# A change to a kernel

A Trainium2 kernel in raw Bass. Each change is traced through the code before it is run; then its result is given, and at the end why.

## The inputs

From the reference program:

~~~python
kernel_name = 'mk_gnn_ffn_d1_gnn_r32_0107b0'
~~~

The reference program's inputs, by name, type and shape:

~~~text
x: float32 [625, 256]
src: int32 [20000]
dst: int32 [20000]
L0_gnn_W0: float32 [512, 256]
L0_gnn_b0: float32 [256]
L0_gnn_W1: float32 [512, 256]
L0_gnn_b1: float32 [256]
L0_gnn_W2: float32 [512, 256]
L0_gnn_b2: float32 [256]
L0_gnn_Wf: float32 [1024, 256]
L0_gnn_bf: float32 [256]
L0_ffn_Wg: float32 [256, 8]
L0_ffn_bg: float32 [8]
L0_ffn_W1: float32 [8, 256, 512]
L0_ffn_b1: float32 [8, 512]
L0_ffn_W2: float32 [8, 512, 256]
L0_ffn_b2: float32 [8, 256]
~~~

## The kernel

This version passes the check below. Parts that the changes do not touch are left out, as marked.

~~~python
import concourse.bass as bass
from concourse import mybir
from contextlib import ExitStack
import numpy as np
NODES = 625
EDGES = 20000
D = 256
LEVELS = 3
EXPERTS = 8
HID = 512
EPS = 1e-5
P = 128
NT = -(-NODES // P)
NPAD = NT * P
LAST = NODES - (NT - 1) * P
KC = D // P
HC = HID // P
EP = 125
ET = EDGES // EP
# ... lines 20 to 31 stand in the diff
SLOT_TILES = MAX_TILES + AHEAD
def build(nc, x, src, dst, W, B, Wf, bf, Wg, bg, W1, b1, W2, b2, out):
    f32, f32r = mybir.dt.float32, mybir.dt.float32r
    bf16, i32, i16, u32 = mybir.dt.bfloat16, mybir.dt.int32, mybir.dt.int16, mybir.dt.uint32
    ALU = mybir.AluOpType
    ACT = mybir.ActivationFunctionType
    AX = mybir.AxisListType
    ds = bass.ds
    ys_dram = nc.dram_tensor("ys_rows", [MAX_TILES * P, D], f32, kind="Internal").ap()
    ctx = ExitStack()
    with ctx:
        def sb(name, shape, dt, scope=ctx):
            return scope.enter_context(nc.sbuf_tensor(name, shape, dt))
        def sem(name):
            return ctx.enter_context(nc.semaphore(name))
# ... lines 47 to 52 left out
        ident = sb("ident", [P, P], f32)
        ones_rowf = sb("ones_rowf", [1, P], f32)
        ones_sq = sb("ones_sq", [P, P], f32r)
# ... lines 56 to 62 left out
        newton = sb("newton", [P, NT], f32)
        iota_lo = sb("iota_lo", [P, P], i16)
        gnn = ExitStack()
# ... lines 66 to 84 stand in the diff
        ys_hi = sb("ys_hi", [P, NT, 2 * D], f32r, gnn)
        ys_lo = sb("ys_lo", [P, NT, 2 * D], f32r, gnn)
# ... lines 87 to 111 stand in the diff
        b2_bc = sb("b2_bc", [P, EXPERTS, D], f32, ffn)
        x2 = sb("x2", [P, NT, D], f32, ffn)
        x2_hi = sb("x2_hi", [P, NT, D], f32r, ffn)
        x2_lo = sb("x2_lo", [P, NT, D], f32r, ffn)
        x2_t = sb("x2_t", [P, KC, NPAD], f32, ffn)
# ... lines 117 to 148 left out
        y_back = sb("y_back", [P, NT, 2, D], f32, ffn)
        ffn.close()
        bank = [ctx.enter_context(nc.psum_tensor(f"bank{i}", [P, 512], f32)) for i in range(2)]
        cnt_ps = ctx.enter_context(nc.psum_tensor("cnt_ps", [P, 1024], f32))
        bank += [cnt_ps[:, 0:512], cnt_ps[:, 512:1024]]
        bank += [ctx.enter_context(nc.psum_tensor("bank4", [P, 512], f32))]
        g_ps = [ctx.enter_context(nc.psum_tensor(f"g_ps{i}", [P, 512], f32)) for i in range(3)]
# ... lines 156 to 161 stand in the diff
        ffn_w_in = sem("ffn_w_in")
        ffn_b_in = sem("ffn_b_in")
        consts = sem("consts")
        x_zeroed = sem("x_zeroed")
        pool_chain = sem("pool_chain")
        w_split = sem("w_split")
        b_split = sem("b_split")
# ... lines 169 to 181 stand in the diff
        xn_t_done = sem("xn_t_done")
# ... lines 183 to 194 stand in the diff
        ys_hi_done = sem("ys_hi_done")
        ys_ready = sem("ys_ready")
        z_done = sem("z_done")
# ... lines 198 to 221 left out
        out_stored = sem("out_stored")
        block = ctx.enter_context(nc.Block())
        x_rows = x[0:(NT - 1) * P, :].rearrange("(t p) d -> p t d", p=P)
# ... lines 225 to 242 stand in the diff
            for i, b in enumerate(B + [bf]):
                sp.dma_start(b_rows[i:i + 1, :], b.unsqueeze(0)).then_inc(small_in, 16)
            for l in range(LEVELS + 1):
                if l:
                    sp.wait_ge(w_split, l)
                if l < LEVELS:
                    sp.dma_start(w_stage[:, 0:2, :, :],
                                 W[l].rearrange("(h k p) d -> p h k d", h=2, k=KC)).then_inc(w_in[l], 16)
                sp.dma_start(w_stage[:, 2, :, :],
                             Wf[l * D:(l + 1) * D, :].rearrange("(k p) d -> p k d", k=KC)).then_inc(w_in[l], 16)
            sp.dma_start(wg_sb[:], Wg.rearrange("(k p) e -> p k e", k=KC)).then_inc(ffn_w_in, 16)
            sp.dma_start(bg_row[:], bg.unsqueeze(0)).then_inc(ffn_w_in, 16)
            for e in range(EXPERTS):
                sp.dma_start(w1_sb[:, e, :, :], W1[e].rearrange("(k p) h -> p k h", k=KC)).then_inc(ffn_w_in, 16)
                sp.dma_start(w2_sb[:, e, :, :], W2[e].rearrange("(k p) d -> p k d", k=HC)).then_inc(ffn_w_in, 16)
# ... lines 258 to 260 left out
            sp.wait_ge(x1_ready, NT)
            for e in range(EXPERTS):
                sp.dma_start(b1_bc[:, e, :], b1[e].partition_broadcast(P)).then_inc(ffn_b_in, 16)
            sp.dma_start(b2_bc[:], b2.rearrange("e d -> (e d)").partition_broadcast(P)
                         .rearrange("p (e d) -> p e d", e=EXPERTS)).then_inc(ffn_b_in, 16)
            sp.wait_ge(route_ready, 1)
            tiles = sp.value_load(owner_i[0:1, SLOT_TILES:SLOT_TILES + 1], min_val=MIN_TILES, max_val=MAX_TILES)
            sp.wait_ge(rows_filled, 16)
            with sp.Fori(0, tiles) as s:
                sp.wait_ge(y_ready, s + 1)
                sp.dma_start(ys_dram[ds(s * P, P), :], y_sb[:, ds(s, 1), :]).then_inc(y_stored, 16)
            for t in range(NT):
                rows = P if t < NT - 1 else LAST
                sp.wait_ge(out_ready, t + 1)
                sp.dma_start(out[t * P:t * P + rows, :], x1_sb[0:rows, t, :]).then_inc(out_stored, 16)
            sp.wait_ge(out_stored, 16 * NT)
        @block.gpsimd
        def _(pool):
            n = [0]
            def chain(ins):
                n[0] += 1
                ins.then_inc(pool_chain, 1)
                pool.wait_ge(pool_chain, n[0])
            pool.memset(x_sb[:, NT - 1, :], 0.0).then_inc(x_zeroed, 1)
            chain(pool.memset(ident[:], 0.0))
            pool.affine_select(out=ident[:], in_=ident[:], compare_op=ALU.not_equal, fill=1.0, base=0,
# ... lines 287 to 308 stand in the diff
            pool.wait_ge(small_in, 16 * (LEVELS + 1))
            chain(pool.tensor_copy(b_hi[:], b_rows[:]))
            pool.tensor_tensor(b_lo[:], b_rows[:], b_hi[:].bitcast(f32), ALU.subtract).then_inc(b_split, 1)
            def split_weights(l):
                r = l % 2
                pool.wait_ge(w_in[l], 32 if l < LEVELS else 16)
                if l >= 2:
# ... lines 316 to 323 stand in the diff
                pool.wait_ge(pool_chain, n[0])
                for i, part in parts:
                    pool.tensor_tensor(w_lo[:, r, :, i * D:(i + 1) * D], part,
                                       w_hi[:, r, :, i * D:(i + 1) * D].bitcast(f32), ALU.subtract)\
                        .then_inc(pool_chain, 1)
# ... lines 329 to 344 stand in the diff
                      allow_small_or_imprecise_dtypes=True).then_inc(ffn_consts, 1)
            pool.iota(node_id[:], pattern=[[P, NT]], base=0, channel_multiplier=1,
                      allow_small_or_imprecise_dtypes=True).then_inc(ffn_consts, 1)
            pool.iota(iota_s[:], pattern=[[1, SLOT_TILES], [0, EXPERTS]], base=0, channel_multiplier=0,
                      allow_small_or_imprecise_dtypes=True).then_inc(ffn_consts, 1)
            pool.memset(zeros_e[:], 0.0).then_inc(ffn_consts, 1)
            pool.iota(iota_slot[:], pattern=[[P, SLOT_TILES], [1, P]], base=0, channel_multiplier=0,
                      allow_small_or_imprecise_dtypes=True).then_inc(ffn_consts, 1)
# ... lines 353 to 355 left out
            pool.sem_inc(rows_stored, 1)
# ... lines 357 to 365 left out
        def _(act):
            act.wait_ge(var_ready, 1)
            act.activation(std[:], var_eps[:], ACT.Sqrt).then_inc(std_ready, 1)
            for i, (h, c) in enumerate(Z_OUT):
                act.wait_ge(ht_f_done, i + 1)
                a, b = HALVES[h]
                act.copy(ht_hi[:, c, a:b], ht_f[:, c, a:b]).then_inc(ht_hi_done, 1)
            def ys_upper(l, t):
# ... lines 374 to 392 stand in the diff
                        ys_upper(l, t)
                for i, (h, c) in enumerate(Z_OUT):
                    act.wait_ge(ht_f_done, 4 * (l + 1) + i + 1)
                    a, b = HALVES[h]
# ... lines 397 to 404 stand in the diff
                    act.wait_ge(up_done, s)
                act.copy(xt[:], gather_ps()).then_inc(xt_ready, 1)
                if s == 0:
# ... lines 408 to 410 left out
            tiles = act.value_load(owner_i[0:1, SLOT_TILES:SLOT_TILES + 1], min_val=MIN_TILES, max_val=MAX_TILES)
            with act.Fori(0, tiles) as s:
# ... lines 413 to 416 left out
                act.copy(xt[:], gather_ps()).then_inc(xt_ready, 1)
        @block.vector
        def _(dve):
            n = [0]
            def chain(ins):
                n[0] += 1
                ins.then_inc(vec, 1)
                dve.wait_ge(vec, n[0])
            def layer_norm_stats(tile_of, round_):
# ... lines 426 to 431 left out
                dve.tensor_scalar(var_eps[:], mv[:, :, 1], EPS, None, ALU.add).then_inc(var_ready, 1)
# ... lines 433 to 435 left out
                chain(dve.tensor_tensor(newton[:], newton[:], var_eps[:], ALU.mult))
                chain(dve.tensor_scalar(newton[:], newton[:], -0.5, 1.5, ALU.mult, ALU.add))
                chain(dve.tensor_tensor(rstd[:], rstd[:], newton[:], ALU.mult))
            dve.wait_ge(edges_in, 32)
            dve.tensor_single_scalar(hi_nat[:], src_nat[:], 7, ALU.arith_shift_right).then_inc(vec, 1)
            chain_after = dve.tensor_single_scalar(lo_nat[:], src_nat[:], P - 1, ALU.bitwise_and)
# ... lines 442 to 486 stand in the diff
                dve.tensor_scalar(xn[:, t, :], x_sb[:, t, :], mv[:, t, 0:1], rstd[:, t:t + 1],
                                  ALU.subtract, ALU.mult).then_inc(xn_ready, 1)
            def ht_lower(i):
                h, c = Z_OUT[i % 4]
                a, b = HALVES[h]
                dve.wait_ge(ht_hi_done, i + 1)
                dve.tensor_tensor(ht_lo[:, c, a:b], ht_f[:, c, a:b], ht_hi[:, c, a:b].bitcast(f32),
                                  ALU.subtract).then_inc(ht_ready, 1)
            def ys_lower(l, t):
                k = l * NT + t
                dve.wait_ge(ys_hi_done, k + 1)
                dve.tensor_tensor(ys_lo[:, t, :], bank[ys_bank(l, t)][:, :], ys_hi[:, t, :].bitcast(f32),
                                  ALU.subtract).then_inc(ys_ready, 1)
            for i, (h, c) in enumerate(Z_OUT):
                dve.wait_ge(xn_t_done, i + 1)
                a, b = HALVES[h]
# ... lines 503 to 537 stand in the diff
                        ys_lower(l, t)
                for i, (h, c) in enumerate(Z_OUT):
                    a, b = HALVES[h]
                    dve.wait_ge(z_done, 4 * l + i + 1)
                    dve.scalar_tensor_tensor(ht_f[:, c, a:b], bank[i][:, 0:b - a], 0.0, rdeg[:, a:b],
                                             ALU.max, ALU.mult).then_inc(ht_f_done, 1)
                    ht_lower(4 * (l + 1) + i)
            dve.wait_ge(g_done, 1)
            for t in range(NT):
                dve.tensor_tensor(x1_sb[:, t, :], g_tile(t), x_sb[:, t, :], ALU.add).then_inc(x1_ready, 1)
            dve.wait_ge(x1_ready, NT)
            layer_norm_stats(lambda t: x1_sb[:, t, :], 2)
            for t in range(NT):
                dve.tensor_scalar(x2[:, t, :], x1_sb[:, t, :], mv[:, t, 0:1], rstd[:, t:t + 1],
                                  ALU.subtract, ALU.mult).then_inc(x2_ready, 1)
# ... lines 553 to 555 left out
            for i in range(NT):
                dve.wait_ge(x2_t_ps, i + 1)
                dve.tensor_copy(x2_t[:, :, i * P:(i + 1) * P],
                                bank[i % 2][:, 0:D].rearrange("p (k s) -> p k s", k=KC)).then_inc(x2_t_ready, 1)
# ... lines 560 to 570 left out
            for k in range(2):
                last = dve.tensor_tensor(pick[:, k, :, :], iota_e[:], best_f[:, :, k:k + 1].broadcast_to((P, NT, EXPERTS)),
# ... lines 573 to 608 left out
            def add_b1(s):
                e = expert_of(s)
                dve.tensor_tensor(h_pre[:], bank[1][:, :], b1_bc[:, ds(e, 1), :], ALU.add).then_inc(pre_ready, 1)
# ... lines 612 to 615 left out
            for k in range(2):
                last = dve.tensor_tensor(slot_pick[:, k, :, :], pick[:, k, :, :], slot[:], ALU.mult)
# ... lines 618 to 620 left out
            dve.sem_inc(route_ready, 1)
# ... lines 622 to 627 left out
            with dve.Fori(0, tiles) as s:
                dve.wait_ge(t_done, s + 1)
                dve.tensor_copy(h_t[:], bank[2].rearrange("p (k s) -> p k s", k=HC)).then_inc(h_t_ready, 1)
# ... lines 631 to 646 left out
        def _(pe):
            def exact3(out_, lhs, rhs, first, last):
                (lh, ll), (rh, rl) = lhs, rhs
                pe.matmul(out_, lh, rh, start=first, stop=False, skip_group_check=True)
                pe.matmul(out_, lh, rl, start=False, stop=False, skip_group_check=True)
                return pe.matmul(out_, ll, rh, start=False, stop=last, skip_group_check=True)
            pe.wait_ge(consts, 1)
            pe.wait_ge(edge_nat_done, 2)
            for a in range(2):
                for j in range(EH):
# ... lines 657 to 673 stand in the diff
                last.then_inc(xn_t_done, 1)
            def ys_product(l, t):
                r, cols, o = l % 2, slice(t * P, (t + 1) * P), bank[ys_bank(l, t)]
                for k in range(KC):
                    exact3(o[:, :], (ht_hi[:, k, cols], ht_lo[:, k, cols]),
                           (w_hi[:, r, k, 0:2 * D], w_lo[:, r, k, 0:2 * D]), k == 0, False)
                pe.matmul(o[:, D:2 * D], row_pick[:, l, :], b_hi[:], start=False, stop=False,
                          skip_group_check=True)
                pe.matmul(o[:, D:2 * D], row_pick[:, l, :], b_lo[:], start=False, stop=True,
                          skip_group_check=True).then_inc(ys_done, 1)
            def g_product(l, t):
                r, cols = l % 2, slice(t * P, (t + 1) * P)
                for k in range(KC):
                    last = exact3(g_tile(t), (ht_hi[:, k, cols], ht_lo[:, k, cols]),
                                  (w_hi[:, r, k, 2 * D:], w_lo[:, r, k, 2 * D:]), False,
                                  l == LEVELS and k == KC - 1)
                return last
            pe.wait_ge(b_split, 2)
            for t in range(NT):
                pe.matmul(g_tile(t), row_pick[:, LEVELS, :], b_hi[:], start=t % 2 == 0, stop=False,
# ... lines 694 to 738 stand in the diff
                    for t in range(NT):
                        pe.wait_ge(ht_ready, 4 * l + (2 if t < 3 else 4))
# ... lines 741 to 764 stand in the diff
                last = g_product(LEVELS, t)
            last.then_inc(g_done, 1)
# ... lines 767 to 774 left out
            for t in range(NT):
                pe.wait_ge(x2_t_ready, t + 1)
                o = bank[4][:, t * EXPERTS:(t + 1) * EXPERTS]
                for k in range(KC):
                    pe.matmul(o, x2_t[:, k, t * P:(t + 1) * P], wg_sb[:, k, :], start=k == 0, stop=False,
                              skip_group_check=True)
# ... lines 781 to 787 left out
            def gather(s):
                pe.wait_ge(hot_ready, s + 1)
                for k in range(KC):
                    o = bank[0][:, k * P:(k + 1) * P]
                    for t in range(NT):
                        pe.matmul(o, x2_hi[:, t, k * P:(k + 1) * P], hot_slot[:, t, :], start=t == 0, stop=False,
                                  skip_group_check=True)
# ... lines 795 to 841 left out
~~~

## The check

Each version is built for the chip and then run in the instruction-level simulator with its race detector on. The run must end, and the outputs must be finite and agree with the reference within bounds. A version can fail by a data race, a semaphore race, a deadlock, NaN or inf, wrong values, a read of memory that it has not written, or a refusal by the build. The simulator fills memory that was never written with NaN and refuses most reads of bytes that still belong to an earlier tile. The race detector takes semaphore waits and drains, with what follows from them, as order. Queue order serves between TensorE's matmuls and transposes, except in the row-tile case below; on another engine it does not order a compute instruction's write after an earlier compute instruction's read, whatever the distance. It also counts as data races, when nothing orders them, two engines on one PSUM bank and 32-partition quadrant, reads included; two matmuls from different row tiles of one tiling mode into one bank and quadrant; and two Pool instructions in which different Q7 cores both read or both write the same 16 partitions, the cores being counted from each operand's start partition. A wait on an engine's compute instruction covers its earlier compute instructions. Most reads of SBUF or PSUM bytes last written under another tensor's name are refused, padding included.

## Change 1, to the kernel above

~~~diff
--- before.py
+++ after.py
@@ -20,12 +20,17 @@
 EH = 2
 EQ = ET // EH
 assert EP * ET == EDGES and EQ * EH == ET and EQ <= P
-WD = 32
-NW = NPAD // WD
-GROUPS = NT
-WPG = NW // GROUPS
-SHIFT = ET
-RING = 8
+CT = 5
+CHUNKS = ET // CT
+UNROLL = 4
+TURNS = CHUNKS // UNROLL
+WD = 48
+AW = NPAD + WD
+MAX_PASSES = -(-NODES // WD)
+KEY = 1024
+EXACT = 4096
+COVER = EXACT // (CT * EP)
+SEGMENTS = 4
 MAX_TILES = (2 * NODES + EXPERTS * (P - 1)) // P
 MIN_TILES = -(-2 * NODES // P)
 AHEAD = 3
@@ -66,19 +71,15 @@
         w_stage = sb("w_stage", [P, 3, KC, D], f32, gnn)
         w_hi = sb("w_hi", [P, 2, KC, 3 * D], f32r, gnn)
         w_lo = sb("w_lo", [P, 2, KC, 3 * D], f32r, gnn)
-        w_diff = sb("w_diff", [P, KC, D], f32, gnn)
         b_rows = sb("b_rows", [LEVELS + 1, D], f32, gnn)
         b_hi = sb("b_hi", [LEVELS + 1, D], f32r, gnn)
         b_lo = sb("b_lo", [LEVELS + 1, D], f32r, gnn)
         row_pick = sb("row_pick", [LEVELS + 1, LEVELS + 1, P], f32r, gnn)
-        a_f = sb("a_f", [P, NT, P], f32, gnn)
-        a_hi = sb("a_hi", [P, NT, NPAD], f32r, gnn)
-        a_lo = sb("a_lo", [P, NT, NPAD], f32r, gnn)
-        deg = sb("deg", [P, P], f32, gnn)
+        a_f = sb("a_f", [P, NT, AW], f32, gnn)
+        a_hi = sb("a_hi", [P, NT, AW], f32r, gnn)
         rdeg = sb("rdeg", [P, NPAD], f32, gnn)
-        dg_f = sb("dg_f", [P, P], f32, gnn)
+        dg_f = sb("dg_f", [P, NT, P], f32, gnn)
         dg_hi = sb("dg_hi", [P, NT, P], f32r, gnn)
-        dg_lo = sb("dg_lo", [P, NT, P], f32r, gnn)
         ht_f = sb("ht_f", [P, KC, NPAD], f32, gnn)
         ht_hi = sb("ht_hi", [P, KC, NPAD], f32r, gnn)
         ht_lo = sb("ht_lo", [P, KC, NPAD], f32r, gnn)
@@ -87,25 +88,28 @@
         xn = x1_sb
         src_nat = sb("src_nat", [EQ, EH, EP], i32, gnn)
         dst_nat = sb("dst_nat", [EQ, EH, EP], i32, gnn)
+        dst_chunk = sb("dst_chunk", [CHUNKS, CT * EP], i32, gnn)
         hi_nat = sb("hi_nat", [EQ, EH, EP], i32, gnn)
         lo_nat = sb("lo_nat", [EQ, EH, EP], i32, gnn)
         edge_nat = sb("edge_nat", [EQ, 2, EH, EP], f32, gnn)
-        edge_col = sb("edge_col", [EP, 2, ET], f32, gnn)
-        span = sb("span", [EQ, 2, EH], f32, gnn)
-        tile_id = sb("tile_id", [EQ, 2, EH], f32, gnn)
-        win_lo = sb("win_lo", [EQ, EH, NW], f32, gnn)
-        touch_a = sb("touch_a", [EQ, EH, NW], f32, gnn)
-        touch = sb("touch", [EQ, EH, NW], f32, gnn)
-        reach = sb("reach", [EQ, 2, EH, NW], f32, gnn)
-        reach_col = sb("reach_col", [2 * EH * NW, 1], f32, gnn)
-        reach_row = sb("reach_row", [1, 2, EH, NW], f32, gnn)
-        range_row = sb("range_row", [1, 4, NW], f32, gnn)
-        zero_row = sb("zero_row", [1, NW], f32, gnn)
-        range_i = sb("range_i", [1, 3, NW], i32, gnn)
-        iota_key = sb("iota_key", [P, NT, NPAD], i16, gnn)
-        hot_lo = sb("hot_lo", [EP, RING, P], bf16, gnn)
-        hot_key = sb("hot_key", [EP, RING, NT, WD], bf16, gnn)
-        zeros_bf = sb("zeros_bf", [1, NT * WD], bf16, gnn)
+        edge_key = sb("edge_key", [EP, ET], f32, gnn)
+        edge_rel = sb("edge_rel", [EP, 2, ET], f32, gnn)
+        edge_turn = sb("edge_turn", [EP, 2, UNROLL * CT], f32, gnn)
+        span = sb("span", [CHUNKS, 2], f32, gnn)
+        span_diag = sb("span_diag", [CHUNKS, 2, CHUNKS], f32, gnn)
+        span_bc = sb("span_bc", [P, 2, CHUNKS], f32, gnn)
+        width = sb("width", [1, CHUNKS], f32, gnn)
+        widest = sb("widest", [1, 1], f32, gnn)
+        steps = sb("steps", [1, MAX_PASSES], f32, gnn)
+        needed = sb("needed", [1, MAX_PASSES], f32, gnn)
+        covers = sb("covers", [CHUNKS, CHUNKS], f32, gnn)
+        cover_row = sb("cover_row", [1, 2], f32, gnn)
+        meta = sb("meta", [1, 2], f32, gnn)
+        meta_i = sb("meta_i", [1, 2], i32, gnn)
+        base_i = sb("base_i", [1, CHUNKS], i32, gnn)
+        iota_key = sb("iota_key", [P, NT, WD], i16, gnn)
+        hot_lo = sb("hot_lo", [EP, UNROLL * CT, P], bf16, gnn)
+        hot_key = sb("hot_key", [EP, UNROLL * CT, NT, WD], bf16, gnn)
         gnn.close()
         ffn = ExitStack()
         b1_bc = sb("b1_bc", [P, EXPERTS, HID], f32, ffn)
@@ -156,6 +160,7 @@
         def g_tile(t):
             return g_ps[t // 2][:, (t % 2) * D:(t % 2) * D + D]
         edges_in = sem("edges_in")
+        chunks_in = sem("chunks_in")
         x_in = sem("x_in")
         small_in = sem("small_in")
         w_in = [sem(f"w_in{l}") for l in range(LEVELS + 1)]
@@ -169,13 +174,16 @@
         ffn_consts = sem("ffn_consts")
         vec = sem("vec")
         edge_nat_done = sem("edge_nat_done")
-        reach_done = sem("reach_done")
+        span_ready = sem("span_ready")
+        span_ps = sem("span_ps")
+        covers_ready = sem("covers_ready")
+        covers_ps = sem("covers_ps")
         edge_t_done = sem("edge_t_done")
         edge_col_done = sem("edge_col_done")
-        reach_t_done = sem("reach_t_done")
-        reach_col_done = sem("reach_col_done")
-        reach_row_ps = sem("reach_row_ps")
-        ranges_ready = sem("ranges_ready")
+        base_ready = sem("base_ready")
+        a_zeroed = sem("a_zeroed")
+        window_moved = sem("window_moved")
+        pass_begun = sem("pass_begun")
         var_ready = sem("var_ready")
         std_ready = sem("std_ready")
         xn_ready = sem("xn_ready")
@@ -183,12 +191,13 @@
         ht_hi_done = sem("ht_hi_done")
         ht_f_done = sem("ht_f_done")
         ht_ready = sem("ht_ready")
-        pair_ready = sem("pair_ready")
-        pair_free = sem("pair_free")
-        window_done = sem("window_done")
-        window_free = sem("window_free")
-        a_hi_done = sem("a_hi_done")
-        a_lo_done = sem("a_lo_done")
+        turn_ready = sem("turn_ready")
+        hot_chunk = sem("hot_chunk")
+        chunk_free = sem("chunk_free")
+        chunk_done = sem("chunk_done")
+        a_written = sem("a_written")
+        pane_free = sem("pane_free")
+        a_complete = sem("a_complete")
         cnt_done = sem("cnt_done")
         dg_done = sem("dg_done")
         ys_done = sem("ys_done")
@@ -225,18 +234,19 @@
         HALVES = [(0, 3 * P), (3 * P, NPAD)]
         Z_OUT = [(h, c) for h in range(2) for c in range(KC)]
         def ys_bank(l, t):
-            return 4 if l == 0 or t % 2 == 0 else 0
+            return (4, 2, 3)[t % 3] if l == 0 else (4, 0)[t % 2]
+        SEG_TILES = [[0, 1], [2, 3], [4], []]
         def gather_ps():
             return bank[0][:, 0:D].rearrange("p (k s) -> p k s", k=KC)
-        def load_range(eng, w):
-            first = eng.value_load(range_i[0:1, 0, ds(w, 1)], min_val=0, max_val=ET - 1)
-            end = eng.value_load(range_i[0:1, 1, ds(w, 1)], min_val=1, max_val=ET)
-            shift = eng.value_load(range_i[0:1, 2, ds(w, 1)], min_val=1, max_val=SHIFT + NW * ET)
-            return first, end, shift
+        def passes(eng):
+            return eng.value_load(meta_i[0:1, 0:1], min_val=1, max_val=MAX_PASSES)
+        def window_start(eng, c):
+            return eng.value_load(base_i[0:1, ds(c, 1)], min_val=0, max_val=NPAD)
         @block.sync
         def _(sp):
             sp.dma_start(dst_nat[:], dst.rearrange("(j q e) -> q j e", j=EH, e=EP)).then_inc(edges_in, 16)
             sp.dma_start(src_nat[:], src.rearrange("(j q e) -> q j e", j=EH, e=EP)).then_inc(edges_in, 16)
+            sp.dma_start(dst_chunk[:], dst.rearrange("(c e) -> c e", c=CHUNKS)).then_inc(chunks_in, 16)
             sp.wait_ge(x_zeroed, 1)
             sp.dma_start(x_sb[:, 0:NT - 1, :], x_rows).then_inc(x_in, 16)
             sp.dma_start(x_sb[0:LAST, NT - 1, :], x[(NT - 1) * P:NODES, :]).then_inc(x_in, 16)
@@ -287,22 +297,18 @@
                                pattern=[[-1, P]], channel_multiplier=1).then_inc(consts, 1)
             pool.iota(iota_lo[:], pattern=[[1, P]], base=0, channel_multiplier=0,
                       allow_small_or_imprecise_dtypes=True).then_inc(consts, 1)
-            pool.iota(win_lo[:], pattern=[[0, EH], [WD, NW]], base=0, channel_multiplier=0,
+            pool.iota(iota_key[:], pattern=[[KEY, NT], [1, WD]], base=0, channel_multiplier=0,
                       allow_small_or_imprecise_dtypes=True).then_inc(consts, 1)
-            pool.iota(tile_id[:, 0, :], pattern=[[EQ, EH]], base=1, channel_multiplier=1,
+            pool.iota(steps[:], pattern=[[WD, MAX_PASSES]], base=0, channel_multiplier=0,
                       allow_small_or_imprecise_dtypes=True).then_inc(consts, 1)
-            pool.iota(tile_id[:, 1, :], pattern=[[-EQ, EH]], base=ET, channel_multiplier=-1,
-                      allow_small_or_imprecise_dtypes=True).then_inc(consts, 1)
-            pool.iota(iota_key[:], pattern=[[NPAD, NT], [1, NPAD]], base=0, channel_multiplier=0,
-                      allow_small_or_imprecise_dtypes=True).then_inc(consts, 1)
-            pool.memset(zeros_bf[:], 0.0).then_inc(consts, 1)
-            pool.memset(zero_row[:], 0.0).then_inc(consts, 1)
             pool.memset(ones_rowf[:], 1.0).then_inc(consts, 1)
             pool.memset(ones_sq[:].bitcast(f32), 1.0).then_inc(consts, 1)
             pool.memset(ones_bf[:], 1.0).then_inc(consts, 1)
             chain(pool.memset(tri_bf[:], 0.0))
             pool.affine_select(out=tri_bf[:], in_=tri_bf[:], compare_op=ALU.is_ge, fill=1.0, base=0,
                                pattern=[[-1, P]], channel_multiplier=1).then_inc(consts, 1)
+            pool.memset(a_f[:], 0.0).then_inc(a_zeroed, 1)
+            pool.memset(a_hi[:].bitcast(f32), 0.0).then_inc(a_zeroed, 1)
             pool.wait_ge(consts, 1)
             pool.tensor_copy(row_pick[:], ident[0:LEVELS + 1, 0:LEVELS + 1].unsqueeze(2)
                              .broadcast_to((LEVELS + 1, LEVELS + 1, P))).then_inc(b_split, 1)
@@ -316,8 +322,8 @@
                     pool.wait_ge(z_done if l - 2 < LEVELS else g_done, 4 * (l - 1))
                 parts = [(2, w_stage[:, 2, :, :])]
                 if l < LEVELS:
-                    chain(pool.tensor_tensor(w_diff[:], w_stage[:, 0, :, :], w_stage[:, 1, :, :], ALU.subtract))
-                    parts = [(0, w_stage[:, 1, :, :]), (1, w_diff[:]), (2, w_stage[:, 2, :, :])]
+                    chain(pool.tensor_tensor(w_stage[:, 0, :, :], w_stage[:, 0, :, :], w_stage[:, 1, :, :], ALU.subtract))
+                    parts = [(0, w_stage[:, 1, :, :]), (1, w_stage[:, 0, :, :]), (2, w_stage[:, 2, :, :])]
                 for i, part in parts:
                     pool.tensor_copy(w_hi[:, r, :, i * D:(i + 1) * D], part).then_inc(pool_chain, 1)
                     n[0] += 1
@@ -329,16 +335,7 @@
                     n[0] += 1
                 pool.wait_ge(pool_chain, n[0])
                 pool.sem_inc(w_split, 1)
-            def split_group(g):
-                pool.wait_ge(a_hi_done, WPG * (g + 1))
-                pool.tensor_tensor(a_lo[:, :, g * P:(g + 1) * P], a_f[:],
-                                   a_hi[:, :, g * P:(g + 1) * P].bitcast(f32), ALU.subtract).then_inc(a_lo_done, 1)
-            split_weights(0)
-            for g in range(GROUPS):
-                split_group(g)
-                if g == 0:
-                    split_weights(1)
-            for l in range(2, LEVELS + 1):
+            for l in range(LEVELS + 1):
                 split_weights(l)
             pool.wait_ge(x1_ready, NT)
             pool.iota(iota_e[:], pattern=[[0, NT], [1, EXPERTS]], base=0, channel_multiplier=0,
@@ -374,19 +371,32 @@
                 n = l * NT + t
                 act.wait_ge(ys_done, n + 1)
                 act.copy(ys_hi[:, t, :], bank[ys_bank(l, t)][:, :]).then_inc(ys_hi_done, 1)
-            act.sem_inc(window_free, 2)
-            for g in range(GROUPS):
-                if g >= 1:
-                    act.wait_ge(a_lo_done, g)
-                with act.Fori(0, WPG // 2) as i:
-                    for half in range(2):
-                        act.wait_ge(window_done, i * 2 + (g * WPG + half + 1))
-                        pane = bank[half][:, 0:NT * WD].rearrange("p (n w) -> p n w", n=NT)
-                        act.copy(a_f[:, :, ds(i * (2 * WD) + half * WD, WD)], pane)
-                        act.copy(a_hi[:, :, ds(i * (2 * WD) + (g * P + half * WD), WD)], pane)\
-                            .then_inc(a_hi_done, 1)
-                        act.drain().then_inc(window_free, 1)
-                ys_upper(0, g)
+            def write_turn(turn, g):
+                for c in range(UNROLL):
+                    pane = bank[c % 2][:, 0:NT * WD].rearrange("p (n w) -> p n w", n=NT)
+                    start = window_start(act, g * UNROLL + c)
+                    act.wait_ge(chunk_done, turn * UNROLL + (c + 1))
+                    act.copy(a_f[:, :, ds(start, WD)], pane).then_inc(a_written, 1)
+                    act.wait_ge(pane_free, turn * UNROLL + (c + 2))
+                    act.copy(a_hi[:, :, ds(start, WD)], pane).then_inc(pane_free, 1)
+            act.wait_ge(a_zeroed, 2)
+            act.wait_ge(base_ready, 1)
+            act.sem_inc(a_written, 1)
+            act.sem_inc(pane_free, 2)
+            for i in range(SEGMENTS):
+                with act.Fori(i * TURNS // SEGMENTS, (i + 1) * TURNS // SEGMENTS) as g:
+                    write_turn(g, g)
+                if i:
+                    for t in SEG_TILES[i - 1]:
+                        ys_upper(0, t)
+            n_passes = passes(act)
+            with act.If(n_passes > 1):
+                with act.Fori(1, n_passes) as v:
+                    act.wait_ge(base_ready, v + 1)
+                    act.sem_inc(pass_begun, 1)
+                    with act.Fori(0, TURNS) as g:
+                        write_turn(v * TURNS + g, g)
+            act.drain().then_inc(a_complete, 1)
             for l in range(LEVELS):
                 if l:
                     for t in range(NT):
@@ -397,8 +407,6 @@
                     act.copy(ht_hi[:, c, a:b], ht_f[:, c, a:b]).then_inc(ht_hi_done, 1)
             act.wait_ge(var_ready, 2)
             act.activation(std[:], var_eps[:], ACT.Sqrt).then_inc(std_ready, 1)
-            for i in range(KC * NT):
-                pass
             for s in range(2):
                 act.wait_ge(gathered, s + 1)
                 if s:
@@ -442,45 +450,39 @@
             n[0] += 1
             chain(chain_after)
             dve.tensor_copy(edge_nat[:, 0, :, :], lo_nat[:]).then_inc(edge_nat_done, 1)
-            dve.scalar_tensor_tensor(edge_nat[:, 1, :, :], hi_nat[:], float(NPAD), dst_nat[:], ALU.mult, ALU.add)\
+            dve.scalar_tensor_tensor(edge_nat[:, 1, :, :], hi_nat[:], float(KEY), dst_nat[:], ALU.mult, ALU.add)\
                 .then_inc(edge_nat_done, 1)
-            dve.wait_ge(consts, 6)
-            for j in range(EH):
-                dve.tensor_reduce(span[:, 0, j:j + 1], dst_nat[:, j, :], AX.X, ALU.min)
-                last = dve.tensor_reduce(span[:, 1, j:j + 1], dst_nat[:, j, :], AX.X, ALU.max)
-            chain(last)
-            for j in range(EH):
-                last = dve.tensor_scalar(touch_a[:, j, :], win_lo[:, j, :], span[:, 1, j:j + 1], None, ALU.is_le)
-            chain(last)
-            for j in range(EH):
-                dve.tensor_scalar(touch[:, j, :], win_lo[:, j, :], float(WD), span[:, 0, j:j + 1],
-                                  ALU.add, ALU.is_gt).then_inc(vec, 1)
-                n[0] += 1
-            dve.wait_ge(vec, n[0])
-            chain(dve.tensor_tensor(touch[:], touch[:], touch_a[:], ALU.mult))
-            for k in range(2):
-                for j in range(EH):
-                    dve.tensor_scalar(reach[:, k, j, :], touch[:, j, :], tile_id[:, k, j:j + 1], None, ALU.mult)\
-                        .then_inc(reach_done, 1)
+            dve.wait_ge(chunks_in, 16)
+            chain(dve.tensor_reduce(span[:, 0:1], dst_chunk[:], AX.X, ALU.min))
+            chain(dve.tensor_reduce(span[:, 1:2], dst_chunk[:], AX.X, ALU.max))
+            dve.wait_ge(consts, 1)
+            for i in range(2):
+                dve.tensor_scalar(span_diag[:, i, :], ident[0:CHUNKS, 0:CHUNKS], span[:, i:i + 1], None, ALU.mult)\
+                    .then_inc(span_ready, 1)
             dve.wait_ge(edge_t_done, 1)
-            dve.tensor_copy(edge_col[:], bank[0][0:EP, 0:2 * ET].rearrange("p (a t) -> p a t", a=2)).then_inc(edge_col_done, 1)
-            dve.wait_ge(reach_t_done, 1)
-            dve.tensor_reduce(reach_col[:], bank[1][0:2 * EH * NW, 0:EQ], AX.X, ALU.max).then_inc(reach_col_done, 1)
-            dve.wait_ge(reach_row_ps, 1)
-            chain(dve.tensor_copy(reach_row[:], bank[4][0:1, 0:2 * EH * NW]
-                                  .rearrange("p (k j w) -> p k j w", k=2, j=EH)))
-            first, end, shift, count = (range_row[:, i, :] for i in range(4))
-            chain(dve.tensor_tensor(end, reach_row[:, 0, 0, :], reach_row[:, 0, 1, :], ALU.max))
-            chain(dve.tensor_tensor(first, reach_row[:, 1, 0, :], reach_row[:, 1, 1, :], ALU.max))
-            chain(dve.tensor_scalar(first, first, -1.0, float(ET), ALU.mult, ALU.add))
-            chain(dve.tensor_scalar(first, first, float(ET - 1), None, ALU.min))
-            chain(dve.scalar_tensor_tensor(end, first, 1.0, end, ALU.add, ALU.max))
-            chain(dve.tensor_tensor(count, end, first, ALU.subtract))
-            dve.wait_ge(consts, 8)
-            chain(dve.tensor_tensor_scan(shift, count, zero_row[:], 0.0, ALU.add, ALU.add))
-            chain(dve.tensor_tensor(shift, shift, end, ALU.subtract))
-            chain(dve.tensor_scalar(shift, shift, float(SHIFT), None, ALU.add))
-            dve.tensor_copy(range_i[:], range_row[:, 0:3, :]).then_inc(ranges_ready, 1)
+            cols = bank[0][0:EP, 0:2 * ET].rearrange("p (a t) -> p a t", a=2)
+            dve.tensor_copy(edge_rel[:, 0, :], cols[:, 0, :]).then_inc(edge_col_done, 1)
+            dve.tensor_copy(edge_key[:], cols[:, 1, :]).then_inc(edge_col_done, 1)
+            dve.wait_ge(span_ps, 1)
+            chain(dve.tensor_copy(span_bc[:], bank[1][:, 0:2 * CHUNKS].rearrange("p (a c) -> p a c", a=2)))
+            def set_windows():
+                dve.tensor_tensor(edge_rel[:, 1, :].rearrange("p (c i) -> p c i", i=CT),
+                                  edge_key[:].rearrange("p (c i) -> p c i", i=CT),
+                                  span_bc[0:EP, 0, :].unsqueeze(2).broadcast_to((EP, CHUNKS, CT)), ALU.subtract)
+                dve.tensor_copy(base_i[:], span_bc[0:1, 0, :]).then_inc(base_ready, 1)
+            chain(dve.tensor_tensor(width[:], span_bc[0:1, 1, :], span_bc[0:1, 0, :], ALU.subtract))
+            chain(dve.tensor_reduce(widest[:], width[:], AX.X, ALU.max))
+            dve.wait_ge(consts, 4)
+            chain(dve.tensor_scalar(needed[:], steps[:], widest[:], None, ALU.is_le))
+            chain(dve.tensor_reduce(meta[:, 0:1], needed[:], AX.X, ALU.add))
+            chain(dve.tensor_scalar(covers[:], span_bc[0:CHUNKS, 0, :], span[:, 1:2], None, ALU.is_le))
+            dve.scalar_tensor_tensor(covers[:], span_bc[0:CHUNKS, 0, :], span[:, 0:1], covers[:],
+                                     ALU.is_ge, ALU.mult).then_inc(covers_ready, 1)
+            dve.wait_ge(covers_ps, 1)
+            chain(dve.tensor_reduce(cover_row[:, 0:1], bank[1][0:1, 128:128 + CHUNKS], AX.X, ALU.max))
+            chain(dve.tensor_scalar(meta[:, 1:2], cover_row[:, 0:1], float(COVER), None, ALU.is_gt))
+            chain(dve.tensor_copy(meta_i[:], meta[:]))
+            set_windows()
             dve.wait_ge(x_in, 32)
             layer_norm_stats(lambda t: x_sb[:, t, :], 1)
             for t in range(NT):
@@ -503,35 +505,47 @@
                 dve.tensor_copy(ht_f[:, c, a:b], bank[i][:, 0:b - a]).then_inc(ht_f_done, 1)
             for i in range(4):
                 ht_lower(i)
-            def degree(g):
-                cols = slice(g * P, (g + 1) * P)
-                dve.wait_ge(cnt_done, g + 1)
-                dve.tensor_scalar(deg[:], cnt_ps[:, cols], 1.0, None, ALU.max).then_inc(vec, 1)
-                dve.tensor_tensor(dg_f[:], cnt_ps[:, cols], ident[:], ALU.mult).then_inc(vec, 1)
-                n[0] += 2
-                dve.wait_ge(vec, n[0])
-                dve.reciprocal(rdeg[:, cols], deg[:]).then_inc(vec, 1)
-                n[0] += 1
-                chain(dve.tensor_copy(dg_hi[:, g, :], dg_f[:]))
-                chain(dve.tensor_tensor(dg_lo[:, g, :], dg_f[:], dg_hi[:, g, :].bitcast(f32), ALU.subtract))
-                dve.sem_inc(dg_done, 1)
-            dve.wait_ge(ranges_ready, 1)
-            dve.wait_ge(edge_col_done, 1)
-            for g in range(GROUPS):
-                with dve.Fori(g * WPG, (g + 1) * WPG) as w:
-                    first_t, end_t, shift_t = load_range(dve, w)
-                    with dve.Fori(first_t, end_t) as t:
-                        pair = dve.snap(shift_t + t)
-                        place = dve.snap(pair & (RING - 1))
-                        dve.wait_ge(pair_free, pair)
-                        dve.tensor_scalar(hot_lo[:, ds(place, 1), :], iota_lo[0:EP, :], edge_col[:, 0, ds(t, 1)],
-                                          None, ALU.is_equal)
-                        dve.tensor_scalar(hot_key[:, ds(place, 1), :, :], iota_key[0:EP, :, ds(w * WD, WD)],
-                                          edge_col[:, 1, ds(t, 1)], None, ALU.is_equal).then_inc(pair_ready, 1)
-                ys_lower(0, g)
-                if g:
-                    degree(g - 1)
-            degree(GROUPS - 1)
+            def hot_turn(turn, g):
+                dve.tensor_copy(edge_turn[:], edge_rel[:, :, ds(g * (UNROLL * CT), UNROLL * CT)])\
+                    .then_inc(turn_ready, 1)
+                dve.wait_ge(turn_ready, turn + 1)
+                for c in range(UNROLL):
+                    dve.wait_ge(chunk_free, turn * UNROLL + (c + 1))
+                    for i in range(c * CT, (c + 1) * CT):
+                        dve.tensor_scalar(hot_lo[:, i, :], iota_lo[0:EP, :], edge_turn[:, 0, i:i + 1], None,
+                                          ALU.is_equal)
+                        last = dve.tensor_scalar(hot_key[:, i, :, :], iota_key[0:EP], edge_turn[:, 1, i:i + 1],
+                                                 None, ALU.is_equal)
+                    last.then_inc(hot_chunk, 1)
+                dve.wait_ge(hot_chunk, turn * UNROLL + UNROLL)
+            dve.wait_ge(base_ready, 1)
+            dve.wait_ge(edge_col_done, 2)
+            for i in range(SEGMENTS):
+                with dve.Fori(i * TURNS // SEGMENTS, (i + 1) * TURNS // SEGMENTS) as g:
+                    hot_turn(g, g)
+                if i:
+                    for t in SEG_TILES[i - 1]:
+                        ys_lower(0, t)
+            n_passes = passes(dve)
+            with dve.If(n_passes > 1):
+                with dve.Fori(1, n_passes) as v:
+                    dve.wait_ge(a_written, v * CHUNKS + 1)
+                    dve.tensor_scalar(span_bc[:, 0, :], span_bc[:, 0, :], float(WD), float(NPAD),
+                                      ALU.add, ALU.min).then_inc(window_moved, 1)
+                    dve.wait_ge(window_moved, v)
+                    set_windows()
+                    dve.wait_ge(base_ready, v + 1)
+                    dve.sem_inc(pass_begun, 1)
+                    with dve.Fori(0, TURNS) as g:
+                        hot_turn(v * TURNS + g, g)
+            dve.wait_ge(cnt_done, 1)
+            cnt = cnt_ps[:, 0:NPAD]
+            dve.tensor_tensor(dg_f[:], cnt.rearrange("p (t m) -> p t m", t=NT),
+                              ident[:].unsqueeze(1).broadcast_to((P, NT, P)), ALU.mult).then_inc(dg_done, 1)
+            dve.tensor_scalar(rdeg[:], cnt, 1.0, None, ALU.max).then_inc(dg_done, 1)
+            dve.wait_ge(dg_done, 2)
+            dve.tensor_copy(dg_hi[:], dg_f[:]).then_inc(dg_done, 1)
+            chain(dve.reciprocal(rdeg[:], rdeg[:]))
             for l in range(LEVELS):
                 if l:
                     for t in range(NT):
@@ -657,17 +671,20 @@
                     o = a * ET + j * EQ
                     last = pe.transpose(bank[0][0:EP, o:o + EQ], edge_nat[:, a, j, :], ident[0:EQ, 0:EQ])
             last.then_inc(edge_t_done, 1)
-            pe.wait_ge(reach_done, 2 * EH)
-            pe.transpose(bank[1][0:2 * EH * NW, 0:EQ], reach[:].rearrange("q k j w -> q (k j w)"),
-                         ident[0:EQ, 0:EQ]).then_inc(reach_t_done, 1)
-            pe.wait_ge(reach_col_done, 1)
-            pe.transpose(bank[4][0:1, 0:2 * EH * NW], reach_col[:], ident[0:2 * EH * NW, 0:2 * EH * NW])\
-                .then_inc(reach_row_ps, 1)
+            pe.wait_ge(consts, 6)
+            pe.wait_ge(span_ready, 2)
+            pe.matmul(bank[1][:, 0:2 * CHUNKS], ones_sq[0:CHUNKS, :].bitcast(f32),
+                      span_diag[:].rearrange("q a c -> q (a c)"), start=True, stop=True).then_inc(span_ps, 1)
+            pe.wait_ge(covers_ready, 1)
+            pe.matmul(bank[1][:, 128:128 + CHUNKS], ones_sq[0:CHUNKS, :].bitcast(f32), covers[:],
+                      start=True, stop=True).then_inc(covers_ps, 1)
             pe.wait_ge(edge_t_done, 1)
             for i, (h, c) in enumerate(Z_OUT):
                 a, b = HALVES[h]
                 if i == 0:
-                    pe.wait_ge(edge_col_done, 1)
+                    pe.wait_ge(edge_col_done, 2)
+                if i == 1:
+                    pe.wait_ge(base_ready, 1)
                 for t in range(a // P, b // P):
                     pe.wait_ge(xn_ready, t + 1)
                     last = pe.transpose(bank[i][:, t * P - a:(t + 1) * P - a], xn[:, t, c * P:(c + 1) * P], ident[:])
@@ -694,45 +711,55 @@
                           skip_group_check=True)
                 pe.matmul(g_tile(t), row_pick[:, LEVELS, :], b_lo[:], start=False, stop=False,
                           skip_group_check=True)
-            pe.wait_ge(consts, 12)
-            pe.wait_ge(ranges_ready, 1)
+            def sum_turn(turn, g):
+                for c in range(UNROLL):
+                    pane = bank[c % 2][:, 0:NT * WD]
+                    start = window_start(pe, g * UNROLL + c)
+                    pe.wait_ge(pane_free, turn * UNROLL + (c + 1))
+                    pe.wait_ge(hot_chunk, turn * UNROLL + (c + 1))
+                    for i in range(c * CT, (c + 1) * CT):
+                        last = pe.matmul(pane, hot_lo[:, i, :], hot_key[:, i, :, :].rearrange("p n w -> p (n w)"),
+                                         start=i == c * CT, stop=False, skip_group_check=True)
+                    last.then_inc(chunk_free, 1)
+                    pe.wait_ge(a_written, turn * UNROLL + (c + 1))
+                    pe.matmul(pane, ident[:], a_f[:, :, ds(start, WD)], start=False, stop=True,
+                              skip_group_check=True).then_inc(chunk_done, 1)
+            pe.wait_ge(consts, 8)
+            pe.wait_ge(base_ready, 1)
+            pe.wait_ge(a_zeroed, 2)
             pe.wait_ge(ht_f_done, 4)
-            pe.sem_inc(pair_free, SHIFT + RING - 1)
-            pe.sem_inc(pair_ready, SHIFT - 1)
-            for g in range(GROUPS):
-                with pe.Fori(g * (WPG // 2), (g + 1) * (WPG // 2)) as w2:
-                    for half in range(2):
-                        w = w2 * 2 + half
-                        pane = bank[half][:, 0:NT * WD]
-                        first_t, end_t, shift_t = load_range(pe, w)
-                        pe.wait_ge(window_free, w + 1)
-                        pe.matmul(pane, zeros_bf[:, 0:P], zeros_bf[:], start=True, stop=False, skip_group_check=True)
-                        with pe.Fori(first_t, end_t) as t:
-                            pair = pe.snap(shift_t + t)
-                            place = pe.snap(pair & (RING - 1))
-                            pe.wait_ge(pair_ready, pair)
-                            pe.matmul(pane, hot_lo[:, ds(place, 1), :].rearrange("p a m -> p (a m)"),
-                                      hot_key[:, ds(place, 1), :, :].rearrange("p a n w -> p (a n w)"),
-                                      start=False, stop=False, skip_group_check=True).then_inc(pair_free, 1)
-                        pe.matmul(pane, zeros_bf[:, 0:P], zeros_bf[:], start=False, stop=True,
-                                  skip_group_check=True).then_inc(window_done, 1)
-                if g == 0:
+            pe.sem_inc(chunk_free, UNROLL)
+            for i in range(SEGMENTS):
+                with pe.Fori(i * TURNS // SEGMENTS, (i + 1) * TURNS // SEGMENTS) as g:
+                    sum_turn(g, g)
+                if i == 0:
                     pe.wait_ge(w_split, 1)
                     pe.wait_ge(ht_ready, 4)
-                if g:
-                    pe.wait_ge(ys_ready, g)
-                ys_product(0, g)
-                g_product(0, g)
-                cols = slice(g * P, (g + 1) * P)
-                pe.wait_ge(a_lo_done, g + 1)
-                if g:
-                    pe.wait_ge(dg_done, g)
-                for u in range(NT):
-                    pe.matmul(cnt_ps[:, cols], ones_sq[:], a_hi[:, u, cols], start=u == 0, stop=False,
-                              skip_group_check=True)
-                    last = pe.matmul(cnt_ps[:, cols], ones_sq[:], a_lo[:, u, cols], start=False,
-                                     stop=u == NT - 1, skip_group_check=True)
+                for t in SEG_TILES[i]:
+                    if t >= 3:
+                        pe.wait_ge(ys_ready, t - 2)
+                    ys_product(0, t)
+            n_passes = passes(pe)
+            with pe.If(n_passes > 1):
+                with pe.Fori(1, n_passes) as v:
+                    pe.wait_ge(base_ready, v + 1)
+                    pe.sem_inc(pass_begun, 1)
+                    with pe.Fori(0, TURNS) as g:
+                        sum_turn(v * TURNS + g, g)
+            large = pe.value_load(meta_i[0:1, 1:2], min_val=0, max_val=1)
+            pe.wait_ge(a_complete, 1)
+            pe.wait_ge(ys_ready, NT)
+            parts = [slice(0, 512), slice(512, NPAD)]
+            def degrees(ones, a_t):
+                for cols in parts:
+                    for u in range(NT):
+                        last = pe.matmul(cnt_ps[:, cols], ones, a_t[:, u, cols], start=u == 0, stop=u == NT - 1,
+                                         skip_group_check=True)
                 last.then_inc(cnt_done, 1)
+            with pe.If(large > 0):
+                degrees(ones_sq[:].bitcast(f32), a_f)
+            with pe.Else():
+                degrees(ones_sq[:], a_hi)
             for l in range(LEVELS):
                 if l:
                     pe.wait_ge(w_split, l + 1)
@@ -741,24 +768,32 @@
                         if t >= 2:
                             pe.wait_ge(ys_ready, l * NT + t - 1)
                         ys_product(l, t)
-                    for t in range(NT):
-                        g_product(l, t)
-                if l == 0:
-                    pe.wait_ge(dg_done, GROUPS)
-                for i, (h, c) in enumerate(Z_OUT):
-                    a, b = HALVES[h]
-                    o = bank[i]
-                    m = slice(c * P, (c + 1) * P)
-                    ms = slice(D + c * P, D + (c + 1) * P)
-                    for u in range(NT):
-                        if i == 0:
-                            pe.wait_ge(ys_ready, l * NT + (u + 1 if l == 0 else max(u + 1, NT - 1)))
-                        exact3(o[:, 0:b - a], (ys_hi[:, u, m], ys_lo[:, u, m]),
-                               (a_hi[:, u, a:b], a_lo[:, u, a:b]), u == 0, False)
-                    for j in range(a // P, b // P):
-                        last = exact3(o[:, j * P - a:(j + 1) * P - a], (ys_hi[:, j, ms], ys_lo[:, j, ms]),
-                                      (dg_hi[:, j, :], dg_lo[:, j, :]), False, j == b // P - 1)
-                    last.then_inc(z_done, 1)
+                for t in range(NT):
+                    g_product(l, t)
+                def z_sums(y_parts, a_t, dg_t):
+                    for i, (h, c) in enumerate(Z_OUT):
+                        a, b = HALVES[h]
+                        o = bank[i]
+                        m = slice(c * P, (c + 1) * P)
+                        ms = slice(D + c * P, D + (c + 1) * P)
+                        for u in range(NT):
+                            if i == 0:
+                                pe.wait_ge(ys_ready, l * NT + (u + 1 if l == 0 else max(u + 1, NT - 1)))
+                            for y in y_parts:
+                                pe.matmul(o[:, 0:b - a], y[:, u, m], a_t[:, u, a:b], start=u == 0 and y is y_parts[0],
+                                          stop=False, skip_group_check=True)
+                        if l == 0 and i == 0:
+                            pe.wait_ge(dg_done, 3)
+                        for j in range(a // P, b // P):
+                            for y in y_parts:
+                                last = pe.matmul(o[:, j * P - a:(j + 1) * P - a], y[:, j, ms], dg_t[:, j, :],
+                                                 start=False, stop=j == b // P - 1 and y is y_parts[-1],
+                                                 skip_group_check=True)
+                        last.then_inc(z_done, 1)
+                with pe.If(large > 0):
+                    z_sums([ys_hi[:].bitcast(f32), ys_lo[:].bitcast(f32)], a_f, dg_f)
+                with pe.Else():
+                    z_sums([ys_hi, ys_lo], a_hi, dg_hi)
             pe.wait_ge(w_split, LEVELS + 1)
             for t in range(NT):
                 pe.wait_ge(ht_ready, 4 * LEVELS + (2 if t < 3 else 4))
~~~

### Trace

1. Hunks in order.
- Constants: CT=5, CHUNKS=32, UNROLL=4, TURNS=8, WD=48, AW=688, MAX_PASSES=14, KEY=1024, COVER=6, SEGMENTS=4. ET=160, EQ=80, NPAD=640.
- Buffers: `w_diff`, `a_lo`, `deg`, `dg_lo` go; `a_f`, `a_hi` become [P,5,688]; `dg_f` [P,5,P].
- Edge buffers: new `dst_chunk`, `edge_key`, `edge_rel`, `edge_turn`, `span*`, `covers`, `meta*`, `base_i`; `hot_lo`, `hot_key` hold 20 slots.
- Semaphores: new ones for spans, chunks, panes and passes.
- `ys_bank(0,t)` cycles banks 4,2,3; `SEG_TILES`; register loads `passes`, `window_start`; DMA of `dst_chunk`.
- Pool: fewer iotas, memsets of `a_f` and `a_hi`, in-place weight difference, `split_group` removed.
- ACT: `write_turn` copies panes of banks 0/1 to `a_f`, `a_hi`.
- DVE: spans, `set_windows`, `hot_turn`, pass loop, one degree block.
- PE: span and cover matmuls in bank 1, `sum_turn`, `degrees`, `z_sums` under `If(large)`.

2. Space. Added per partition: `a_f` +11200 B, `a_hi` +960, `hot_key` +7040, `hot_lo` +3072, `dst_chunk` +2500, `dg_f` +2048, edge arrays about +800, spans under 1 KiB. Removed: `a_lo` 12800, `w_diff` 2048, `dg_lo` 2560, `iota_key` 5920, `deg` 512, reach and touch arrays about 1.5 KiB. Net growth is near 3 KiB; several allocations are left out, so no total can be formed.

3. `consts`. Order now: ident 1, iota_lo 2, iota_key 3, steps 4, ones_rowf 5, ones_sq 6, ones_bf 7, tri_bf 8. DVE waits for 4 before `steps`, PE for 6 before `ones_sq`, later for 8. All are reachable and point at the right producer. `iota_key` peaks at 4·1024+47, inside i16.

4. PSUM at the start. The span matmul writes bank 1 columns 0:64; DVE copies them after `span_ps`. The cover matmul writes bank 1 at 128:160 after `covers_ready`, which follows the chained copy into `span_bc`. Does the transpose for i=1 overwrite bank 1 under DVE's reduce of `bank[1][0:1, 128:160]`? `if i == 1: pe.wait_ge(base_ready, 1)` holds it, and the increment comes after that chained reduce. Bank 0 is guarded by `edge_col_done` 2. `covers` is written by a chained instruction before its in-place update.

5. `set_windows`, first call. It reads `edge_key` and `span_bc` and writes `edge_rel[:, 1, :]`. The `edge_key` copy precedes the chained `span_bc` copy, whose wait covers it. The subtraction carries no increment, but `base_ready` sits on the next instruction, and `dve.wait_ge(base_ready, 1)` covers both. `meta_i` is chained earlier, so ACT and PE register loads after their `base_ready` wait are ordered.

6. Chunk handshake, pass 0, with k = turn·4+c.
- `chunk_free` starts at 4. DVE chunk k waits for k+1, so chunk k−4's matmuls have released the slots.
- `pane_free` starts at 2. PE chunk k waits for k+1, i.e. k−1 `a_hi` copies, through chunk k−2, the last user of the same bank.
- `a_written` starts at 1. The accumulate of `a_f` for chunk k waits for k+1, the `a_f` copy of chunk k−1. ACT's copy for k waits on `chunk_done` k+1, after PE's read.
- ACT's `a_hi` copy k waits for `pane_free` k+2, its own previous copy, reached at k=0 by the seed 2.
- k=31: `hot_chunk` 32, `chunk_done` 32, `a_written` 33. `ds(start, 48)` ends at most at 640+48=688=AW.
- `edge_turn` is rewritten only after `hot_chunk` reaches turn·4+4, so the earlier pointer-scalar reads are complete. No cycle appears.

7. `ys` at level 0. PE writes tiles 0,1 (banks 4,2) after segment 0, tile 2 (bank 3) and tile 3 (bank 4) after segment 1, tile 4 (bank 2) after segment 2. Tile 3 waits on `ys_ready` 1, tile 4 on 2. DVE gives those after its segment 1, which needs `chunk_free` 16, that is 12 PE chunks, available inside PE's segment 1; ACT's `ys_upper(0,0)` follows `chunk_done` 16. Both precede PE's wait. Banks 2 and 3 were released by `ht_f_done` 4. `degrees` writes `cnt_ps` (banks 2,3) only after `ys_ready` 5 and `a_complete`.

8. Later passes. Whether `n_passes > 1` depends on `dst`; `setup_inputs` is not printed. A chunk holds 625 edges over 625 nodes. If `dst` is sorted, a chunk spans about 20 nodes on average; if `widest` also stays below 48, only `steps[0]` passes `is_le`, and the `If` is skipped. If it is unsorted, `widest` is near 624 and 13 or 14 passes run. The chunked windows and the old range scheme suit the sorted case, without proving it.

9. The pass body, v=1. DVE waits for `a_written` 33: all `a_f` copies are issued and done, so ACT's and PE's loads of `base_i` for chunk 31 lie behind it (PE's through `chunk_done`). `span_bc` is updated after earlier readers, covered by `base_ready`, and `window_moved` orders the reread. `edge_rel[:, 1, :]` is rewritten after its last read, covered by `turn_ready`. Can ACT's `wait_ge(base_ready, 2)` be met by another increment? Increment 3 needs `a_written` 65, behind that wait. Keys: `hi·1024 + dst − base` outside [0,48) mod 1024 match nothing, since |dst−base| ≤ 640; at the clamp 640 the difference lies in −640..−16, again no match. `pass_begun` is never waited on.

10. Degree block. `cnt` covers 640 columns, written in `parts` 0:512 and 512:640, each with `start` in its own bank. `dg_f` and `rdeg` increment `dg_done` to 2, the wait covers both, the `dg_hi` copy gives 3, and the reciprocal is chained. At level 0, z output i=0 goes to bank 0; banks 2 and 3 are written at i=2,3, after `pe.wait_ge(dg_done, 3)`, so DVE's reads of `cnt` are complete. `rdeg` was last read, and is first overwritten, only within this block.

11. Moved `g_product(0, t)`. It now runs after `degrees`, into `g_ps`, with `w_split` 1 and `ht_ready` 4 waited on earlier. DVE's rewrite of `ht_f` and ACT's of `ht_hi` follow `z_done`, which PE raises after these matmuls in queue order. `split_weights(2)` waits on `z_done` 4, covering the reads of `w_hi[:, 0]`.

12. Pool. The in-place subtraction on `w_stage[:, 0]` follows `w_in[l]` and is chained; the next DMA waits on `w_split` l. The memsets are guarded by `a_zeroed` 2 on ACT and PE. The `a_f` and `a_hi` memsets touch different tensors with the same core mapping.

13. Values and operands. Panes are [128,240] fp32 inside one bank; the group mixes bf16 one-hot matmuls and an fp32 identity matmul with a 3-D moving operand at a register offset. Whether the builder accepts that form, or the memset of `a_hi` through an f32 bitcast, the Trainium skill does not say; the same bitcast memset already writes `ones_sq`, an f32r matmul operand. Counts are small integers; without `a_lo` they rely on f32r exactness up to EXACT=4096, and `large` routes to the fp32 path when more than 6 chunk bases fall in one span. Sorted data gives 1 or 2 if no node's edges reach into more than two chunks.

14. Weighing. No certain fault follows from the printed lines. The riskiest new access is ACT's overlapping write of `a_f[:, :, ds(start, WD)]` against PE's read of the next window, closed by `pe.wait_ge(a_written, turn * UNROLL + (c + 1))` and `act.wait_ge(chunk_done, ...)`. Residual risks are a build refusal over registers or operands, then a race in the branch handling. The forecast is a pass.

Verdict before the run: it passes the check (chance of passing: 62 in 100).

### Result

The version passed the check.

## Why change 1 passed

A near version failed with a data race:

~~~text
RaceCondition: Single-core race (core 0)
WRITE(a_hi) without proper synchronization with prior op WRITE(a_hi) which is Activation instruction #7, but this WRITE is only synchronized with Activation instructions through #6.
Prior Instruction I-312 : ACT TensorCopy out=[dt.float32r@a_hi_set:R[Activation_tmp_313][[3440, 128], [688, 5], [1, 48]]] in=[dt.float32@bank0_set:[[512, 128], [1, 240]]]  update:S[pane_free]++1
Current Instruction I-336 : ACT TensorCopy out=[dt.float32r@a_hi_set:R[Activation_tmp_337][[3440, 128], [688, 5], [1, 48]]] in=[dt.float32@bank1_set:[[512, 128], [1, 240]]]  update:S[pane_free]++1
~~~

From that version to this one:

~~~diff
--- before.py
+++ after.py
@@ -378,4 +378,5 @@
                     act.wait_ge(chunk_done, turn * UNROLL + (c + 1))
                     act.copy(a_f[:, :, ds(start, WD)], pane).then_inc(a_written, 1)
+                    act.wait_ge(pane_free, turn * UNROLL + (c + 2))
                     act.copy(a_hi[:, :, ds(start, WD)], pane).then_inc(pane_free, 1)
             act.wait_ge(a_zeroed, 2)
~~~

The place the near version's run exposes is ACT's pair of copies in `write_turn`. Each `act.copy(a_hi[:, :, ds(start, WD)], pane)` writes 48 columns at a register offset, and neighbouring chunks' windows can overlap. The check's rule decides it: a wait on an engine's compute instruction covers its earlier compute instructions, and outside TensorE queue order alone is not relied on; the message applies that to write after write.

The `a_f` copies are ordered through PE: copy k−1 raises `a_written`, PE's identity matmul for chunk k waits on it and raises `chunk_done`, and ACT waits on that. The `a_hi` copy of chunk k−1 is issued after that increment, so the chain misses it. The message shows exactly this: I-336 (from `bank1`) is synchronized only through #6, likely the `a_f` copy, while I-312 (from `bank0`, updating `pane_free`) is #7.

`act.wait_ge(pane_free, turn * UNROLL + (c + 2))` closes the gap. With the seed `act.sem_inc(pane_free, 2)`, chunk k waits for k+2: met by the seed at k=0, by copy k−1 from k=1 on, 33 at k=31. The kernel before the change followed its `a_hi` copy with `act.drain().then_inc(window_free, 1)`, which the change removed.

The Trainium skill, "PSUM — Partial Sum Buffer", calls the ScalarE queue strict FIFO; whether two such writes could land out of order on a chip is not run.

The trace in hindsight. The forecast was right. Step 6 decided it, tracing the `pane_free` k+2 wait; step 14 ranked `a_f` riskiest, while the near run failed on `a_hi`.

- Step 2: "near 3 KiB" is close; the diff gives 2708 B of growth, unpadded, with `edge_col` already netted in "about +800". Two items are low: the new span, cover, step and meta arrays come to 1044 B, not under 1 KiB, and the small window, touch, reach and range arrays removed come to 2116 B, not about 1.5 KiB.
- Step 10: `rdeg` read "only within this block" is false; the level loop's `scalar_tensor_tensor` reads `rdeg[:, a:b]`, ordered by the chained reciprocal.
- Step 13: "more than 6 chunk bases fall in one span" is reversed; the matmul with `ones_sq` sums `covers` over its partitions, so `large` is set when more than 6 chunk spans cover one chunk's base.

Step 8 leaned to sorted `dst` without proof and step 13 used that case; which branches ran stays unknown. The result settles step 13's build doubts and shows that the space suffices.

To carry over. When a `drain` leaves a loop in which ACT writes windows at register offsets, check each destination tensor separately for a wait that covers its previous write; a handshake through another engine covers only instructions up to the one carrying the increment.
